# A change to a kernel

A Trainium2 kernel in raw Bass. Each change is traced through the code before it is run; then its result is given, and at the end why.

## The inputs

From the reference program:

~~~python
kernel_name = 'mk_cond_resid_d1_seqx_r4_1c5ae6'
~~~

The reference program's inputs, by name, type and shape:

~~~text
x: float32 [128, 64, 256]
cond_1024: float32 [128, 256]
L0_cond_w_q: float32 [256, 256]
L0_cond_b_q: float32 [256]
L0_cond_w_k: float32 [256, 256]
L0_cond_b_k: float32 [256]
L0_cond_w_v: float32 [256, 256]
L0_cond_b_v: float32 [256]
L0_cond_w_o: float32 [256, 256]
L0_cond_b_o: float32 [256]
L0_cond_w_f1: float32 [256, 1024]
L0_cond_b_f1: float32 [1024]
L0_cond_w_f2: float32 [1024, 256]
L0_cond_b_f2: float32 [256]
L0_cond_w_ada: float32 [256, 1536]
L0_cond_b_ada: float32 [1536]
~~~

## The kernel

This version passes the check below. Parts that the changes do not touch are left out, as marked.

~~~python
import math
from contextlib import ExitStack
import numpy as np
import concourse.bass as bass
from concourse import mybir
F32 = mybir.dt.float32
BF16 = mybir.dt.bfloat16
F16 = mybir.dt.float16
ALU = mybir.AluOpType
ACT = mybir.ActivationFunctionType
AX = mybir.AxisListType
P = 128
EPS = 1e-7
EPS2 = 1e-14
LN_TINY = 1e-18
LN_EPS = 1e-6
MAX_ARG = float(np.float32(1.0 - 1e-5))
AM = 0.5 * math.log((1 + MAX_ARG) / (1 - MAX_ARG))
QK_UP = 64.0
SERIES_BELOW = 0.25
def _beta(a, b):
    return math.exp(math.lgamma(a) + math.lgamma(b) - math.lgamma(a + b))
def after(eng, sem, count):
    if isinstance(count, int) and count <= 0:
        return
    eng.wait_ge(sem, count)
def build(nc, x, cond, w_q, b_q, w_k, b_k, w_v, b_v, w_o, b_o, w_f1, b_f1, w_f2, b_f2, w_ada, b_ada, out):
    B, S, D = x.shape
    FF = w_f1.shape[1]
    H = 16
    HD = D // H
    C = D // P
    FC = FF // P
    TB = P // S
    T = B // TB
    HALF = T // 2
    RATIO = _beta(HD / 2, 0.5) / _beta(D / 2, 0.5)
    G = H // 2
    VW = HD + 1
    NF = 3 * H + 3
    SCALE = 1.0 / math.sqrt(HD)
    assert TB == 2 and C == 2 and H == 16 and HD == 16
    with ExitStack() as ctx:
        def sb(name, shape, dt=F32):
            return ctx.enter_context(nc.sbuf_tensor(name, shape, dt))
        def ps(name, shape):
            return ctx.enter_context(nc.psum_tensor(name, shape, F32))
        def sem(name):
            return ctx.enter_context(nc.semaphore(name))
        mod_dram = nc.dram_tensor("mod_rows", (B, 3 * D), F32).ap()
        mod2_dram = nc.dram_tensor("mod2_rows", (T // 2, TB, 2, 2 * D), F32).ap()
        gate2_dram = nc.dram_tensor("gate2_rows", (T // 2, TB, 2, D), F32).ap()
        x_all = sb("x_all", [P, T, D])
        g_all = sb("g_all", [P, T, D])
        flat = g_all[:, :, :].rearrange("p t d -> p (t d)")
        at = [0]
        def scratch(n):
            at[0] += n
            return flat[:, at[0] - n:at[0]]
# ... lines 60 to 73 left out
        OUT_COLS = slice(P, P + D)
        NORM_COLS = slice(0, 4, 3)
# ... lines 76 to 106 left out
        qkT = sb("qkT", [P, 2, G, P], F16)
# ... lines 108 to 128 left out
        xa = sb("xa", [P, 2, D])
        gates2 = (gate[:, :, :], bqkv[:, 0:2 * D].rearrange("p (j d) -> p j d", j=2))
        mod_b = sb("mod_b", [P, 2, 2 * D])
        mods2 = (mod[:, :, :], mod_b[:, :, :])
        qk4s = (qk4[:, :, :, :, :], mod_b[:, :, :].rearrange("p j n -> p (j n)").bitcast(F16).rearrange(
            "p (a h r d) -> p a h r d", a=2, h=H, r=4))
        lnx2 = (lnx, t)
        t2 = qkT[:, :, :, :].rearrange("p a g n -> p (a g n)").bitcast(F32).rearrange(
            "p (k j d) -> p k j d", k=2, j=2)
        t2T = qk4[:, :, :, :, :].rearrange("p a h r d -> p (a h r d)").bitcast(F32).rearrange(
            "p (k j c n) -> p k j c n", k=2, j=2, c=C)
        t2s = pT[:, :, :, :].rearrange("p e g n -> p (e g n)").rearrange("p (k j d) -> p k j d", k=2, j=2)
        bias_left = xa[:, :, :].rearrange("p j d -> p (j d)")
# ... lines 142 to 161 left out
        p_qkv = ps("p_qkv", [P, 1024])
        p_s = ps("p_s", [P, 1024])
        s_bank = [p_s[:, 0:512], p_s[:, 512:1024], p_o[:, 0:512], p_o[:, 512:1024]]
        cond_in = sem("cond_in"); wada_in = sem("wada_in"); bada_in = sem("bada_in")
        w1_in = sem("w1_in"); w2_in = sem("w2_in"); b1_in = sem("b1_in")
# ... lines 167 to 180 left out
        rt_ready = sem("rt_ready"); ln_rows = sem("ln_rows"); ct_ready = sem("ct_ready")
        tT_psum = sem("tT_psum"); tT_ready = sem("tT_ready")
        qkv_psum = sem("qkv_psum"); u_ready = sem("u_ready"); u_squared = sem("u_squared")
        heads_summed = sem("heads_summed"); rows_summed = sem("rows_summed"); roots_ready = sem("roots_ready"); rlim_ready = sem("rlim_ready")
        ln_taken = sem("ln_taken"); y0_ready = sem("y0_ready"); newton = sem("newton"); fac_ready = sem("fac_ready");
        qk_ready = sem("qk_ready"); high_ready = sem("high_ready"); low_ready = sem("low_ready"); again_ready = sem("again_ready"); v_ready = sem("v_ready")
        rows_begun = sem("rows_begun"); qkT_in = sem("qkT_in")
        s_psum = sem("s_psum"); p_ready = sem("p_ready")
        attend_begun = sem("attend_begun"); o_psum = sem("o_psum"); rden_ready = sem("rden_ready"); o_ready = sem("o_ready")
        oT_psum = sem("oT_psum"); oT_ready = sem("oT_ready")
        z_psum = sem("z_psum"); z_ready = sem("z_ready"); zg_ready = sem("zg_ready")
        xg_summed = sem("xg_summed"); z_squared = sem("z_squared"); zg_squared = sem("zg_squared")
        stats_kept = sem("stats_kept")
# ... lines 194 to 210 left out
        def row(k):
            if k >= 26:
                return bn[:, :, :].rearrange("p t k -> p (t k)")[:, (k - 26) * T:(k - 25) * T]
            return arrays[:, k, :]
        x_t = x.rearrange("(t b) s d -> (b s) t d", b=TB)
        out_t = out.rearrange("(t b) s d -> (b s) t d", b=TB)
        def bcast(vec, n):
            return vec.rearrange("(a n) -> a n", a=1).broadcast_to([P, n])
        def mod_row(i, b, lo, hi):
            return mod_dram[bass.ds(TB * i + b, 1), lo:hi].broadcast_to([S, hi - lo])
        def pair_row(dram, i, b):
            row_ = dram[bass.ds(i, 1), b, :, :].rearrange("a j n -> a (j n)")
            return row_.broadcast_to([S, row_.shape[-1]])
        L_A, L_B, L_C, L_D, L_E, L_H, L_L, L_G = 0, 1, 2, 3, 4, 5, 6, 7
        FIRST = 8
        M_A, M_Q, M_B, M_N, M_P, M_D, M_O = 0, 1, 2, 6, 7, 8, 9
        TURN = 8
        GROUP = 4
        TAIL = 3
        FIN_STEPS = 15
        def run_slots(eng, slot, first, items, slots):
            for s in range(first):
                slot(s // 2, s % 2)
            with eng.Fori(first // 2, items // 2) as h:
                slot(h, 0)
                slot(h, 1)
            for s in range(items, slots):
                slot(s // 2, s % 2)
        def count(n):
            return min(n, T) if isinstance(n, int) else n
        def run_tiles(eng, slot):
            run_slots(eng, slot, FIRST, T, T + L_G)
        def run_pairs(eng, slot):
            for s in range(HALF + M_O):
                slot(s // TURN, s % TURN)
        def on(h, off, lag, items=T):
            return not isinstance(h, int) or 0 <= 2 * h + off - lag < items
        def at_start(h, off):
            return isinstance(h, int) and h == 0 and off == 0
        def on2(h, off, lag):
            return not isinstance(h, int) or 0 <= TURN * h + off - lag < HALF
        def on_sum(h, off, lag):
            return not isinstance(h, int) or 0 <= TURN * h + off - lag < HALF - TAIL
        def group_at(h, off, lag):
            if (off - lag) % GROUP or not on2(h, off, lag):
                return None
            return (TURN // GROUP) * h + (off - lag) // GROUP
        def parity(off, lag):
            return ((off - lag) % TURN) // GROUP
        block = ctx.enter_context(nc.Block())
        @block.sync
        def _(sp):
# ... lines 263 to 276 left out
            def slot(h, off):
                if on(h, off, L_A):
                    i, k = 2 * h + off, off % 2
                    after(sp, t_ready, i - 1)
                    for b in range(TB):
                        sp.dma_start(mod[S * b:S * b + S, k, :], mod_row(i, b, 0, 2 * D)).then_inc(mod_in[k], 16)
                if on(h, off, L_H):
                    i, k = 2 * h + off - L_H, (off - L_H) % 2
                    sp.wait_ge(again_ready, 2 * i + 2)
                    after(sp, s_psum, i)
                    sp.sem_inc(rows_begun, 1)
                    sp.dma_start(qkT[:, :, :, :].rearrange("p a g n -> p (a g) n"),
                                 qk4s[k].rearrange("p a h r d -> p (a h r d)"), transpose=True).then_inc(qkT_in, 16)
                if on(h, off, L_L):
                    i, k = 2 * h + off - L_L, (off - L_L) % 2
                    after(sp, zg_ready, i - 1)
                    for b in range(TB):
                        sp.dma_start(gate[S * b:S * b + S, k, :], mod_row(i, b, 2 * D, 3 * D)).then_inc(gate_in[k], 16)
            run_tiles(sp, slot)
# ... lines 296 to 323 left out
        def _(pool):
# ... lines 325 to 341 left out
            def token_root(i, k):
                pool.wait_ge(t_squared, i + 1)
                after(pool, ct_ready, i - 1)
                pool.tensor_tensor(rt[:, k:k + 1], ss_t[:, k:k + 1], c_mhalf[:, 0:1], ALU.pow).then_inc(rt_ready, 1)
            def head_roots(i):
                pool.wait_ge(y0_ready, i + 1)
                pool.wait_ge(rows_summed, i + 1)
                after(pool, roots_ready, i)
                pool.tensor_tensor(nw[:, 0, :], y0[:, :], y0[:, :], ALU.mult).then_inc(newton, 1)
                pool.wait_ge(newton, 4 * i + 1)
                pool.tensor_tensor(nw[:, 1, :], nw[:, 0, :], hs[:, :], ALU.mult).then_inc(newton, 1)
                pool.wait_ge(newton, 4 * i + 2)
                pool.tensor_tensor(nw[:, 2, :], nw[:, 1, :], c_three[:, :], ALU.subtract).then_inc(newton, 1)
                pool.wait_ge(newton, 4 * i + 3)
                pool.tensor_tensor(nw[:, 3, :], nw[:, 2, :], y0[:, :], ALU.mult).then_inc(newton, 1)
                pool.wait_ge(newton, 4 * i + 4)
                after(pool, fac_ready, i)
                pool.tensor_tensor(roots[:, :], nw[:, 3, :], c_fac[:, :], ALU.mult).then_inc(roots_ready, 1)
            def scale_v(i, k):
                pool.wait_ge(fac_ready, i + 1)
                pool.wait_ge(ones_set, 1)
                after(pool, o_psum, i - 1)
                pool.tensor_tensor(v[:, k, :, 0:HD], u[:, k, 2 * D:3 * D].rearrange("p (h d) -> p h d", d=HD),
                                   fac[:, 2 * H:3 * H].unsqueeze(2).broadcast_to([P, H, HD]), ALU.mult).then_inc(v_ready, 1)
            def low_parts(i, k):
                pool.wait_ge(high_ready, i + 1)
                pool.wait_ge(qk_ready, 2 * i + 2)
                after(pool, qkT_in, 16 * (i - 1))
                big = qk4s[k]
                low = bass.AP(big.tensor, big.offset + 2 * HD, [[8 * H * HD, P], [4 * H * HD - HD, 2], [4 * HD, H], [1, HD]])
                pool.tensor_tensor(low, qk[:, :].rearrange("p (a h d) -> p a h d", a=2, d=HD), big[:, :, :, 0, :],
                                   ALU.subtract).then_inc(low_ready, 1)
            def keep_stats(i, k):
                pool.wait_ge(z_squared, i + 1)
                pool.wait_ge(zg_squared, i + 1)
                pool.wait_ge(xg_summed, i + 1)
                pool.tensor_copy(stats[:, bass.ds(i, 1), :].rearrange("p a n -> p (a n)"), st[:, k, :]).then_inc(stats_kept, 1)
            def slot(h, off):
                if on(h, off, L_C):
                    token_root(2 * h + off - L_C, (off - L_C) % 2)
                if on(h, off, L_E):
                    low_parts(2 * h + off - L_E, (off - L_E) % 2)
                    scale_v(2 * h + off - L_E, (off - L_E) % 2)
                if on(h, off, L_D):
                    head_roots(2 * h + off - L_D)
                if on(h, off, L_G):
                    keep_stats(2 * h + off - L_G, (off - L_G) % 2)
            run_tiles(pool, slot)
            def token_roots2(i):
                pool.wait_ge(t2_squared, 2 * i + 2)
                after(pool, ct2_ready, i)
                pool.tensor_tensor(rt2[:, :], ss2[:, :], c_mhalf[:, 0:2], ALU.pow).then_inc(rt2_ready, 1)
            def inner_roots(i):
                pool.wait_ge(hh_ready, i + 1)
                after(pool, ch_ready, i)
                pool.tensor_tensor(rh[:, :], hh[:, :], c_mhalf[:, 0:2], ALU.pow).then_inc(rh_ready, 1)
            def output_roots(g, q):
                pool.wait_ge(ff_squared, 2 * GROUP * g + 2 * GROUP)
                after(pool, fin_step, FIN_STEPS * (g - 1) + 1)
                pool.tensor_tensor(rf[:, :], fst[:, q, 0, :], c_mhalf[:, :], ALU.pow).then_inc(rf_ready, 1)
            def norm_roots(g):
                pool.wait_ge(fin_step, FIN_STEPS * g + 4)
                pool.tensor_tensor(ina[:, :], fin[:, 3, :], c_mhalf[:, :], ALU.pow).then_inc(ina_ready, 1)
            def slot2(h, off):
                slots = TURN * h + off
                if on2(h, off, M_B):
                    inner_roots(slots - M_B)
                if group_at(h, off, M_N) is not None:
                    output_roots(group_at(h, off, M_N), parity(off, M_N))
                if on2(h, off, M_A):
                    token_roots2(slots - M_A)
                if group_at(h, off, M_N) is not None:
                    norm_roots(group_at(h, off, M_N))
# ... lines 415 to 433 left out
        def _(act):
# ... lines 435 to 450 left out
            def rsq():
                asked[0] += 1
                act.wait_ge(vec_asks, asked[0])
                act.activation(row(W1_), row(W0), ACT.Ln).then_inc(ln_rows, 1)
                rsqs[0] += 1
                act.wait_ge(ln_rows, rsqs[0])
                act.activation(row(W2_), row(W1_), ACT.Exp, scale=-0.5).then_inc(act_answers, 1)
            def elementwise(f, src, dst):
                asked[0] += 1
                act.wait_ge(vec_asks, asked[0])
                act.activation(row(dst), row(src), f).then_inc(act_answers, 1)
# ... lines 462 to 469 left out
            for m in range(C):
                act.activation(wff[:, m, OUT_COLS], p_s[:, m * 512:m * 512 + D], ACT.Copy).then_inc(ffw_made, 1)
                act.activation(wff[:, m, 3 * P * m:3 * P * m + P], s_bank[2 + m][:, m * P:m * P + P], ACT.Copy).then_inc(ffw_made, 1)
            act.activation(wff[:, 0, 3 * P:4 * P], s_bank[2][:, P:2 * P], ACT.Copy, scale=2.0).then_inc(ffw_made, 1)
            act.activation(bias_left[0:3, OUT_COLS], p_oz[0:3, 0:D], ACT.Copy).then_inc(ffw_made, 1)
            act.activation(bias_left[0:3, :].rearrange("p (b n) -> p b n", n=P)[:, NORM_COLS, :],
                           p_oz[0:3, D:2 * D].rearrange("p (b n) -> p b n", n=P), ACT.Copy, scale=2.0).then_inc(ffw_made, 1)
            def high_parts(i, k):
                act.wait_ge(qk_ready, 2 * i + 2)
                after(act, qkT_in, 16 * (i - 1))
                act.activation(qk4s[k][:, :, :, 0, :], qk[:, :].rearrange("p (a h d) -> p a h d", a=2, d=HD), ACT.Copy).then_inc(high_ready, 1)
            def evac_oT(i):
                act.wait_ge(oT_psum, i + 1)
                after(act, z_psum, i)
                act.activation(oT[:, :, :, :].rearrange("p e b s -> p b e s"), p_oz[:, 0:D].rearrange("p (b e s) -> p b e s", b=TB, e=2),
                               ACT.Copy).then_inc(oT_ready, 1)
            def evac_tT(i, k):
                act.wait_ge(tT_psum, i + 1)
                after(act, qkv_psum, i - 1)
                act.activation(tT[:, k, :, :].rearrange("p c n -> p (c n)"), p_t[:, 0:D], ACT.Copy).then_inc(tT_ready, 1)
            def square_u(i, k):
                act.wait_ge(u_ready, i + 1)
                after(act, heads_summed, i)
                act.activation(usq[:, :], u[:, k, :], ACT.Square).then_inc(u_squared, 1)
            def square_t(i, k):
                act.wait_ge(t_ready, i + 1)
                after(act, rt_ready, i - 1)
                after(act, t_squared, i)
                act.activation(junk[:, 0, :], t[:, :], ACT.Square, accum_out=ss_t[:, k:k + 1]).then_inc(t_squared, 1)
            def inverse_norms(i):
                act.wait_ge(rows_summed, i + 1)
                after(act, y0_ready, i)
                act.activation(lnh[:, :], hs[:, :], ACT.Ln, bias=c_tiny[:, 0:1]).then_inc(ln_taken, 1)
                act.wait_ge(ln_taken, i + 1)
                after(act, roots_ready, i)
                act.activation(y0[:, :], lnh[:, :], ACT.Exp, scale=-0.5).then_inc(y0_ready, 1)
            def square_z(i, k):
                act.wait_ge(z_ready, i + 1)
                after(act, stats_kept, i - 1)
                after(act, z_squared, i)
                act.activation(junk[:, 1, :], z[:, :], ACT.Square, accum_out=st[:, k, 0:1]).then_inc(z_squared, 1)
            def square_zg(i, k):
                act.wait_ge(zg_ready, i + 1)
                after(act, zg_squared, i)
                act.activation(junk[:, 2, :], g_all[:, bass.ds(i, 1), :].rearrange("p a d -> p (a d)"),
                               ACT.Square, accum_out=st[:, k, 3:4]).then_inc(zg_squared, 1)
            def exp_scores(i):
                act.wait_ge(s_psum, i + 1)
                after(act, o_psum, i)
                act.activation(pT[:, :, :, :].rearrange("p e g n -> p (e g n)"), p_s[:, :],
                               ACT.Exp, scale=SCALE / (QK_UP * QK_UP)).then_inc(p_ready, 1)
            def slot(h, off):
                if on(h, off, L_D):
                    square_u(2 * h + off - L_D, (off - L_D) % 2)
                if on(h, off, L_B):
                    evac_tT(2 * h + off - L_B, (off - L_B) % 2)
                if on(h, off, L_G):
                    square_z(2 * h + off - L_G, (off - L_G) % 2)
                if on(h, off, L_E):
                    high_parts(2 * h + off - L_E, (off - L_E) % 2)
                if on(h, off, L_A):
                    square_t(2 * h + off - L_A, (off - L_A) % 2)
                if on(h, off, L_D):
                    inverse_norms(2 * h + off - L_D)
                if on(h, off, L_L):
                    evac_oT(2 * h + off - L_L)
                if on(h, off, L_H):
                    exp_scores(2 * h + off - L_H)
                if on(h, off, L_G):
                    square_zg(2 * h + off - L_G, (off - L_G) % 2)
            run_tiles(act, slot)
            def scale_x(i, j):
                n = 2 * i + j
                after(act, x1_ready, n - 1)
                act.activation(xa[:, j, :], x_all[:, bass.ds(n, 1), :].rearrange("p a d -> p (a d)"), ACT.Copy,
                               scale=arrays[:, ALPHA, bass.ds(n, 1)]).then_inc(xa_ready, 1)
# ... lines 546 to 555 left out
            def square_t2(i, j, k):
                n = 2 * i + j
                act.wait_ge(t2_ready, n + 1)
                after(act, rt2_ready, i)
                after(act, t2_squared, n - 1)
                act.activation(junk2[:, 0, j, :], t2[:, k, j, :], ACT.Square, accum_out=ss2[:, j:j + 1]).then_inc(t2_squared, 1)
            def clip_rows(i, j, k):
                act.wait_ge(ct2_ready, i + 1)
                after(act, qf_ready, 2 * (i - 1))
                after(act, t2T_psum, i - 1)
                act.activation(t2s[:, k, j, :], t2[:, k, j, :], ACT.Copy, scale=ct2[:, k, j:j + 1]).then_inc(t2s_ready, 1)
            def evac_t2T(i, k):
                act.wait_ge(t2T_psum, i + 1)
                after(act, ff_psum, 2 * (i - 1))
                act.activation(t2T[:, k, :, :, :].rearrange("p j c n -> p (j c n)"), p_t[:, :], ACT.Copy).then_inc(t2T_ready, 1)
            def square_ff(i, j, q, col):
                n = 2 * i + j
                act.wait_ge(ff_ready, n + 1)
                after(act, ff_squared, n - 1)
                act.activation(junk2[:, 1, j, :], ff[:, j, :], ACT.Square, accum_out=fst[:, q, 0, col + j:col + j + 1]).then_inc(ff_squared, 1)
            def square_fg(i, j, r, q, col):
                n = 2 * i + j
                act.wait_ge(fg_ready, n + 1)
                after(act, fg_squared, n - 1)
                act.activation(junk2[:, 2, j, :], fgs[r][:, j, :], ACT.Square, accum_out=fst[:, q, 1, col + j:col + j + 1]).then_inc(fg_squared, 1)
            def tanh_norm(g):
                act.wait_ge(fin_step, FIN_STEPS * g + 5)
                act.activation(th[:, :], fin[:, 4, :], ACT.Tanh).then_inc(th_ready, 1)
            def diagonals(i, k, q, col, g):
                act.wait_ge(al2_ready, g + 1)
                act.wait_ge(be2_ready, g + 1)
                after(act, out_psum, i - 1)
                for j in range(2):
                    for n, fac2 in enumerate((al2, be2)):
                        act.activation(diags[k][j][n], ident[:, :], ACT.Copy, scale=fac2[:, q, col + j:col + j + 1]).then_inc(diag_ready, 1)
            def evac_out(i, k):
                act.wait_ge(out_psum, i + 1)
                act.activation(x_all[:, bass.ds(2 * i, 2), :].rearrange("p a d -> p (a d)"), s_bank[2 + k][:, :], ACT.Copy).then_inc(out_ready, 1)
# ... lines 594 to 623 left out
        def _(pe):
# ... lines 625 to 631 left out
            for k in range(FC // 2):
                after(pe, w1T_made, k - 1)
                for m in range(4):
                    fc, c = 2 * k + m // 2, m % 2
                    mm = pe.transpose(s_bank[2 + k % 2][:, m * P:m * P + P], w1[:, c, fc * P:fc * P + P], ident[:, :])
                mm.then_inc(w1T_psum, 1)
            pe.wait_ge(wada_in, 16)
            pe.wait_ge(scale_plus, 2)
# ... lines 640 to 642 left out
            for n, bank in enumerate((p_qkv[:, 0:512], p_qkv[:, 512:1024], p_oz[:, :])):
                for c in range(C):
                    pe.matmul(bank, condT[:, c, :], wada[:, c, n * 512:n * 512 + 512], start=c == 0, stop=False)
                mm = pe.matmul(bank, one_row, bada[:, n * 512:n * 512 + 512], start=False, stop=True)
            mm.then_inc(ada_psum, 1)
            pe.wait_ge(w1T_made, FC // 2)
            pe.wait_ge(w2_in, 16)
            pe.wait_ge(b1rep_made, 2)
            pe.wait_ge(ada_made, 2)
            def inner_sum(dst, lhs, rhs):
                for fc in range(FC):
                    mm = pe.matmul(dst, lhs(fc), rhs(fc), start=fc == 0, stop=fc == FC - 1)
                return mm
# ... lines 656 to 665 left out
            def transpose_t(i):
                pe.wait_ge(t_ready, i + 1)
                after(pe, tT_ready, i)
                for c in range(C):
                    mm = pe.transpose(p_t[:, c * P:c * P + P], t[:, c * P:c * P + P], ident[:, :])
                mm.then_inc(tT_psum, 1)
            def output_waits(i):
                pe.wait_ge(o_ready, i + 1)
                after(pe, z_ready, i)
            def transpose_o(i):
                for b in range(TB):
                    mm = pe.transpose(p_oz[:, b * P:b * P + P], o[:, b, :, :].rearrange("p g d -> p (g d)"), ident[:, :])
                mm.then_inc(oT_psum, 1)
            def project_o(i):
                pe.wait_ge(oT_ready, i + 1)
                for c in range(C):
                    mm = pe.matmul(p_oz[:, 0:D], oT[:, c, :, :].rearrange("p b s -> p (b s)"), wo[:, c, :], start=c == 0, stop=c == C - 1)
                mm.then_inc(z_psum, 1)
            def scores_wait(i):
                pe.wait_ge(qkT_in, 16 * i + 16)
                after(pe, p_ready, i)
            def scores(i):
                for g in range(G):
                    for e in range(2):
                        rows = slice(64 * e, 64 * e + 64)
                        for b in range(TB):
                            tok = slice(S * b, S * b + S)
                            col = 512 * e + S * g
                            mm = pe.matmul(p_s[tok, col:col + S], qkT[rows, 1, g, tok], qkT[rows, 0, g, tok], start=True, stop=True,
                                           skip_group_check=True)
                mm.then_inc(s_psum, 1)
            def qkv(i, k, a):
                if a == 0:
                    pe.wait_ge(tT_ready, i + 1)
                    after(pe, u_ready, i)
                for c in range(C):
                    mm = pe.matmul(p_qkv[:, a * D:a * D + D], tT[:, k, c, :], wqkv[:, c, a * D:a * D + D], start=c == 0, stop=c == C - 1)
                return mm
            def attend(i, k):
                pe.wait_ge(p_ready, i + 1)
# ... lines 706 to 708 left out
                for g in range(G):
                    for b in range(TB):
                        keys = slice(S * b, S * b + S)
                        for e in range(2):
                            col = 512 * b + g * VW
                            mm = pe.matmul(p_o[S * e:S * e + S, col:col + VW], pT[keys, e, g, :], v[keys, k, 2 * g + e, :],
                                           start=True, stop=True, skip_group_check=True)
                mm.then_inc(o_psum, 1)
            def slot(h, off):
                if isinstance(h, int) and 2 * h + off == 2:
                    pe.wait_ge(ffw_made, 8)
                if on(h, off, L_B):
# ... lines 721 to 726 left out
                    attend(2 * h + off - L_L, (off - L_L) % 2)
                if on(h, off, L_C):
                    qkv(i, k, 2).then_inc(qkv_psum, 1)
                if on(h, off, L_L):
                    output_waits(2 * h + off - L_L)
                if on(h, off, L_H):
                    scores_wait(2 * h + off - L_H)
                if on(h, off, L_L):
                    transpose_o(2 * h + off - L_L)
                if on(h, off, L_H):
                    scores(2 * h + off - L_H)
                if on(h, off, L_L):
                    project_o(2 * h + off - L_L)
            run_tiles(pe, slot)
            def transpose_t2(i, k):
                pe.wait_ge(t2s_ready, 2 * i + 2)
                after(pe, t2T_ready, i)
                for m in range(4):
                    mm = pe.transpose(p_t[:, m * P:m * P + P], t2s[:, k, m // 2, (m % 2) * P:(m % 2) * P + P], ident[:, :])
                mm.then_inc(t2T_psum, 1)
            def inner_start(i, k):
                after(pe, qf_ready, 2 * (i - 1))
                after(pe, ff_ready, 2 * (i - 1))
                for j in range(2):
                    pe.matmul((p_qkv, p_s)[k][:, 512 * j:512 * j + 512], ones16[:, :], ff_bias[:, :], start=True, stop=False)
            def inner(i, j, k):
                pe.wait_ge(t2T_ready, i + 1)
                for c in range(C):
                    mm = pe.matmul((p_qkv, p_s)[k][:, 512 * j + c * P:512 * j + 512], t2T[:, k, j, c, :], wff[:, c, c * P:2 * D],
                                   start=False, stop=c == C - 1)
                mm.then_inc(ff_psum, 1)
            def add_up(i, k, r):
                pe.wait_ge(diag_ready, 4 * i + 4)
                pe.wait_ge(fg_ready, 2 * i + 2)
                after(pe, out_ready, i - 1)
                for j in range(2):
                    acc = s_bank[2 + k][:, j * D:j * D + D]
                    xt, x1 = (big[:, bass.ds(2 * i + j, 1), :].rearrange("p a d -> p (a d)") for big in (x_all, g_all))
                    pe.matmul(acc, ident[:, :], xt, start=True, stop=False)
                    pe.matmul(acc, diags[k][j][0], x1, start=False, stop=False)
                    mm = pe.matmul(acc, diags[k][j][1], fgs[r][:, j, :], start=False, stop=True)
                mm.then_inc(out_psum, 1)
            def slot2(h, off):
                slots = TURN * h + off
                if on_sum(h, off, M_O):
                    add_up(slots - M_O, (off - M_O) % 2, (off - M_O) % TURN)
                if on2(h, off, M_Q):
                    i, k = slots - M_Q, (off - M_Q) % 2
                    transpose_t2(i, k)
                    inner_start(i, k)
                    for j in range(2):
                        inner(i, j, k)
# ... lines 779 to 782 left out
        def _(dve):
# ... lines 784 to 800 left out
            def step(ins):
                ins.then_inc(vec_step, 1)
                steps[0] += 1
                dve.wait_ge(vec_step, steps[0])
            def tt(dst, a, b, f):
                step(dve.tensor_tensor(row(dst), row(a), row(b), f))
            def ts(dst, a, s1, f1_, s2=None, f2_=None):
                if f2_ is None:
                    step(dve.tensor_scalar(row(dst), row(a), s1, None, f1_))
                else:
                    step(dve.tensor_scalar(row(dst), row(a), s1, s2, f1_, f2_))
            def stt(dst, a, s1, b, f1_, f2_):
                step(dve.scalar_tensor_tensor(out=row(dst), in0=row(a), scalar=s1, in1=row(b), op0=f1_, op1=f2_))
            def ask():
                dve.drain().then_inc(vec_asks, 1)
                asks[0] += 1
            def take():
                dve.wait_ge(act_answers, asks[0])
            def take_rsq(dst):
                take()
                tt(W3, W2_, W2_, ALU.mult)
                stt(W3, W3, -0.5, W0, ALU.mult, ALU.mult)
                stt(dst, W3, 1.5, W2_, ALU.add, ALU.mult)
            def log_map_argument():
                take_rsq(W4)
                tt(W5, W0, W4, ALU.mult)
                ts(W5, W5, MAX_ARG, ALU.min)
                ts(W6, W5, -1.0, ALU.mult, 1.0, ALU.add)
                step(dve.reciprocal(row(W6), row(W6)))
                stt(W7, W5, 1.0, W6, ALU.add, ALU.mult)
                ask()
            def log_map_series():
                tt(W9, W5, W5, ALU.mult)
                ts(W10, W9, 1.0 / 15, ALU.mult)
                for m in (13, 11, 9, 7, 5, 3):
                    stt(W10, W10, 1.0 / m, W9, ALU.add, ALU.mult)
                stt(W10, W10, 1.0, W5, ALU.add, ALU.mult)
                tt(W10, W10, W4, ALU.mult)
            def log_map_norm(var):
                take()
                stt(W8, W8, 0.5, W4, ALU.mult, ALU.mult)
                tt(W10, W10, W8, ALU.subtract)
                stt(W10, W5, SERIES_BELOW, W10, ALU.is_lt, ALU.mult)
                tt(W12, W8, W10, ALU.add)
                tt(W0, W12, W12, ALU.mult)
                stt(W0, var, 0.0, W0, ALU.max, ALU.mult)
                ts(W0, W0, LN_EPS, ALU.add)
                ask()
            def scale_of_norm(dst):
                take_rsq(W4)
                tt(dst, W12, W4, ALU.mult)
            def tile_of(big, i):
                return big[:, bass.ds(i, 1), :].rearrange("p a d -> p (a d)")
            def modulate(i, k, half):
                dve.wait_ge(mod_in[k], 32 * half + 32)
                after(dve, t_ready, i)
                dve.scalar_tensor_tensor(out=lnx[:, :], in0=tile_of(x_all, i), scalar=arrays[:, MEAN, bass.ds(i, 1)],
                                         in1=mod[:, k, D:2 * D], op0=ALU.subtract, op1=ALU.mult).then_inc(ln_half, 1)
# ... lines 859 to 898 left out
            def shift_t(i, k):
                dve.wait_ge(ln_half, i + 1)
                after(dve, tT_psum, i)
                after(dve, t_squared, i)
                dve.scalar_tensor_tensor(out=t[:, :], in0=lnx[:, :], scalar=arrays[:, R1, bass.ds(i, 1)],
                                         in1=mod[:, k, 0:D], op0=ALU.mult, op1=ALU.add).then_inc(t_ready, 1)
            def clip_t(i, k):
                dve.wait_ge(rt_ready, i + 1)
                after(dve, u_ready, i - 1)
                dve.tensor_scalar(ct[:, k:k + 1], rt[:, k:k + 1], AM, 1.0, ALU.mult, ALU.min).then_inc(ct_ready, 1)
            def project(i, k):
                dve.wait_ge(qkv_psum, i + 1)
                dve.wait_ge(ct_ready, i + 1)
                after(dve, qk_ready, 2 * i - 2)
                after(dve, v_ready, i - 1)
                after(dve, u_squared, i - 1)
                dve.scalar_tensor_tensor(out=u[:, k, :], in0=p_qkv[:, 0:3 * D], scalar=ct[:, k:k + 1],
                                         in1=bqkv[:, :], op0=ALU.mult, op1=ALU.add).then_inc(u_ready, 1)
            def sum_squares(i):
                dve.wait_ge(u_squared, i + 1)
                after(dve, roots_ready, i)
                dve.tensor_reduce(hs[:, 0:3 * H], usq[:, :].rearrange("p (a d) -> p a d", d=HD), AX.X, ALU.add).then_inc(heads_summed, 1)
            def sum_rows(i):
                dve.wait_ge(heads_summed, i + 1)
                dve.tensor_reduce(hs[:, 3 * H:NF], hs[:, 0:3 * H].rearrange("p (a h) -> p a h", h=H), AX.X, ALU.add).then_inc(rows_summed, 1)
            def softmax_sums(i):
                dve.wait_ge(o_psum, i + 1)
                after(dve, o_ready, i)
                dve.reciprocal(rden[:, :, :], p_oh[:, :, :, HD]).then_inc(rden_ready, 1)
            def normalise(i):
                dve.wait_ge(rden_ready, i + 1)
                after(dve, oT_psum, i)
                dve.tensor_tensor(o[:, :, :, :], p_oh[:, :, :, 0:HD],
                                  rden[:, :, :].unsqueeze(3).broadcast_to([P, TB, G, HD]), ALU.mult).then_inc(o_ready, 1)
            def add_bo(i):
                dve.wait_ge(z_psum, i + 1)
                after(dve, z_squared, i)
                after(dve, zg_ready, i)
                dve.tensor_tensor(z[:, :], p_oz[:, 0:D], bo[:, :], ALU.add).then_inc(z_ready, 1)
            def gate_z(i, k, half):
                dve.wait_ge(z_ready, i + 1)
                dve.wait_ge(gate_in[k], 32 * half + 32)
                after(dve, stats_kept, i - 1)
                dve.scalar_tensor_tensor(out=tile_of(g_all, i), in0=z[:, :], scalar=1.0, in1=gate[:, k, :],
                                         op0=ALU.mult, op1=ALU.mult, accum_out=st[:, k, 1:2]).then_inc(zg_ready, 1)
            def dot_x(i, k):
                dve.wait_ge(zg_ready, i + 1)
                after(dve, xg_summed, i)
                dve.scalar_tensor_tensor(out=junk[:, 3, :], in0=tile_of(x_all, i), scalar=1.0, in1=tile_of(g_all, i),
                                         op0=ALU.mult, op1=ALU.mult, accum_out=st[:, k, 2:3]).then_inc(xg_summed, 1)
            def limit(i):
                dve.wait_ge(roots_ready, i + 1)
                after(dve, fac_ready, i)
                dve.tensor_tensor(rlim[:, :], roots[:, 3 * H:NF], c_lim[:, :], ALU.min).then_inc(rlim_ready, 1)
            def factors(i):
                dve.wait_ge(rlim_ready, i + 1)
                after(dve, qk_ready, 2 * i)
                after(dve, v_ready, i)
                dve.tensor_tensor(fac[:, :].rearrange("p (a h) -> p a h", a=3),
                                  roots[:, 0:3 * H].rearrange("p (a h) -> p a h", a=3),
                                  rlim[:, :].unsqueeze(2).broadcast_to([P, 3, H]), ALU.min).then_inc(fac_ready, 1)
            def scale_qk(i, k):
                dve.wait_ge(fac_ready, i + 1)
                after(dve, low_ready, i)
                for a in range(2):
                    part = slice(a * D, a * D + D)
                    dve.tensor_tensor(qk[:, part].rearrange("p (h d) -> p h d", d=HD), u[:, k, part].rearrange("p (h d) -> p h d", d=HD),
                                      fac[:, a * H:a * H + H].unsqueeze(2).broadcast_to([P, H, HD]), ALU.mult).then_inc(qk_ready, 1)
            def repeat_parts(i, k):
                dve.wait_ge(high_ready, i + 1)
                dve.wait_ge(low_ready, i + 1)
                after(dve, qkT_in, 16 * (i - 1))
                q4, k4 = (qk4s[k][:, a, :, :, :].rearrange("p h (y z) d -> p h y z d", y=2) for a in range(2))
                dve.tensor_copy(q4[:, :, :, 1, :], q4[:, :, :, 0, :]).then_inc(again_ready, 1)
                dve.tensor_copy(k4[:, :, 1, :, :], k4[:, :, 0, :, :]).then_inc(again_ready, 1)
            def slot(h, off):
                if on(h, off, L_E):
                    limit(2 * h + off - L_E)
                if on(h, off, L_A) and not at_start(h, off):
                    modulate(2 * h + off - L_A, (off - L_A) % 2, h + (off - L_A) // 2)
                if on(h, off, L_E):
                    factors(2 * h + off - L_E)
                    scale_qk(2 * h + off - L_E, (off - L_E) % 2)
                if on(h, off, L_A):
                    shift_t(2 * h + off - L_A, (off - L_A) % 2)
# ... lines 984 to 987 left out
                    softmax_sums(2 * h + off - L_L)
                if on(h, off, L_C):
                    clip_t(2 * h + off - L_C, (off - L_C) % 2)
                if on(h, off, L_L):
                    normalise(2 * h + off - L_L)
                if on(h, off, L_E):
                    repeat_parts(2 * h + off - L_E, (off - L_E) % 2)
                if on(h, off, L_C):
                    project(2 * h + off - L_C, (off - L_C) % 2)
                if on(h, off, L_G):
                    gate_z(2 * h + off - L_G, (off - L_G) % 2, h + (off - L_G) // 2)
                    dot_x(2 * h + off - L_G, (off - L_G) % 2)
                if isinstance(h, int) and 2 * h + off == T + L_L - 1:
                    split_ff_bias()
                if on(h, off, L_L):
# ... lines 1003 to 1005 left out
            def first_sum(i, j):
                n = 2 * i + j
                dve.wait_ge(xa_ready, n + 1)
                g = tile_of(g_all, n)
                dve.scalar_tensor_tensor(out=g, in0=g, scalar=arrays[:, BETA, bass.ds(n, 1)], in1=xa[:, j, :],
                                         op0=ALU.mult, op1=ALU.add).then_inc(x1_ready, 1)
            def scale_t2(i, j, k, half):
                n = 2 * i + j
                dve.wait_ge(mod2_in[k], 32 * half + 32)
                dve.wait_ge(x1_ready, n + 1)
                after(dve, t2_ready, n - 1)
                dve.scalar_tensor_tensor(out=lnx2[j][:, :], in0=tile_of(g_all, n), scalar=arrays[:, MEAN1, bass.ds(n, 1)],
                                         in1=mods2[k][:, j, D:2 * D], op0=ALU.subtract, op1=ALU.mult).then_inc(ln2_half, 1)
            dve.wait_ge(stats_kept, T)
# ... lines 1020 to 1074 left out
            def shift_t2(i, j, k):
                n = 2 * i + j
                dve.wait_ge(ln2_half, n + 1)
                after(dve, t2s_ready, n - 3)
                after(dve, t2_squared, n - 3)
                dve.scalar_tensor_tensor(out=t2[:, k, j, :], in0=lnx2[j][:, :], scalar=arrays[:, R2, bass.ds(n, 1)],
                                         in1=mods2[k][:, j, 0:D], op0=ALU.mult, op1=ALU.add).then_inc(t2_ready, 1)
            def clip_t2(i, k):
                dve.wait_ge(rt2_ready, i + 1)
                after(dve, t2s_ready, 2 * (i - 1))
                dve.tensor_scalar(ct2[:, k, :], rt2[:, :], AM, 1.0, ALU.mult, ALU.min).then_inc(ct2_ready, 1)
            def inner_square(i, j, k):
                n = 2 * i + j
                dve.wait_ge(ff_psum, n + 1)
                after(dve, qf_ready, n - 1)
                after(dve, hh_ready, i)
                dve.scalar_tensor_tensor(out=junk2[:, 3, j, :].rearrange("p (b n) -> p b n", n=P), in0=(p_qkv, p_s)[k][:, 512 * j:512 * j + 512].rearrange("p (b n) -> p b n", n=P)[:, NORM_COLS, :],
                                         scalar=1.0, in1=t2s[:, k, j, :].rearrange("p (b n) -> p b n", n=P), op0=ALU.mult, op1=ALU.mult,
                                         accum_out=qf[:, j:j + 1]).then_inc(qf_ready, 1)
            def inner_norm(i):
                dve.wait_ge(qf_ready, 2 * i + 2)
                after(dve, rh_ready, i)
                dve.tensor_scalar(hh[:, :], qf[:, :], bb[:, 0:1], 0.0, ALU.add, ALU.max).then_inc(hh_ready, 1)
            def inner_factors(i):
                dve.wait_ge(rh_ready, i + 1)
                after(dve, ff_ready, 2 * i)
                dve.tensor_scalar(ch[:, :], rh[:, :], AM, 1.0, ALU.mult, ALU.min).then_inc(ch_ready, 1)
            def mlp_output(i, j, k):
                n = 2 * i + j
                dve.wait_ge(ch_ready, i + 1)
                after(dve, ff_squared, n - 1)
                after(dve, fg_ready, n - 1)
                dve.scalar_tensor_tensor(out=ff[:, j, :], in0=(p_qkv, p_s)[k][:, 512 * j + P:512 * j + P + D], scalar=ch[:, j:j + 1],
                                         in1=b2[:, :], op0=ALU.mult, op1=ALU.add).then_inc(ff_ready, 1)
            def gate_mlp(i, j, k, r, half):
                n = 2 * i + j
                dve.wait_ge(ff_ready, n + 1)
                dve.wait_ge(gate2_in[k], 32 * half + 32)
                after(dve, out_psum, i - (TURN - 1))
                dve.tensor_tensor(fgs[r][:, j, :], ff[:, j, :], gates2[k][:, j, :], ALU.mult).then_inc(fg_ready, 1)
            def dot_x1(i, j, r, q, col):
                n = 2 * i + j
                dve.wait_ge(fg_ready, n + 1)
                after(dve, xf_summed, n - 1)
                dve.scalar_tensor_tensor(out=junk[:, j, :], in0=tile_of(g_all, n), scalar=1.0, in1=fgs[r][:, j, :],
                                         op0=ALU.mult, op1=ALU.mult, accum_out=fst[:, q, 2, col + j:col + j + 1]).then_inc(xf_summed, 1)
            def fin_op(g, k, ins):
                ins.then_inc(fin_step, 1)
                dve.wait_ge(fin_step, FIN_STEPS * g + (k + 1))
            def output_norms(g, q):
                dve.wait_ge(rf_ready, g + 1)
                dve.wait_ge(fg_squared, 2 * GROUP * g + 2 * GROUP)
                after(dve, th_ready, g)
                after(dve, ina_ready, g)
                cf, f = fin[:, 0, :], lambda k: fin[:, k, :]
                fin_op(g, 0, dve.tensor_scalar(cf, rf[:, :], AM, 1.0, ALU.mult, ALU.min))
                fin_op(g, 1, dve.tensor_tensor(f(1), cf, cf, ALU.mult))
                fin_op(g, 2, dve.tensor_tensor(f(2), f(1), fst[:, q, 1, :], ALU.mult))
                fin_op(g, 3, dve.tensor_scalar(f(3), f(2), EPS2, None, ALU.add))
            def output_root(g):
                dve.wait_ge(ina_ready, g + 1)
                fin_op(g, 4, dve.tensor_tensor(fin[:, 4, :], fin[:, 3, :], ina[:, :], ALU.mult))
# ... lines 1137 to 1157 left out
            def tail_sums(i):
                dve.wait_ge(al2_ready, HALF // GROUP)
                dve.wait_ge(be2_ready, HALF // GROUP)
                q, r, col = (i // GROUP) % 2, i % TURN, 2 * (i % GROUP)
                for j in range(2):
                    n, half_sum = 2 * i + j, 2 * (i - (HALF - TAIL)) + j
                    dve.scalar_tensor_tensor(out=tile_of(g_all, n), in0=tile_of(g_all, n), scalar=al2[:, q, col + j:col + j + 1],
                                             in1=tile_of(x_all, n), op0=ALU.mult, op1=ALU.add).then_inc(tail_half, 1)
                    dve.wait_ge(tail_half, half_sum + 1)
                    dve.scalar_tensor_tensor(out=tile_of(x_all, n), in0=fgs[r][:, j, :], scalar=be2[:, q, col + j:col + j + 1],
                                             in1=tile_of(g_all, n), op0=ALU.mult, op1=ALU.add).then_inc(tail_ready, 1)
            def slot2(h, off):
                slots = TURN * h + off
# ... lines 1171 to 1208 left out
_WEIGHTS = ["w_q", "b_q", "w_k", "b_k", "w_v", "b_v", "w_o", "b_o", "w_f1", "b_f1", "w_f2", "b_f2", "w_ada", "b_ada"]
_INS = ["x", "cond_1024"] + ["L0_cond_" + n for n in _WEIGHTS]
def kernel(**inputs):
# ... lines 1212 to 1215 left out
    for name in _INS:
        a = np.ascontiguousarray(inputs[name])
        arrays[f"in_{name}"] = a
        args.append(nc.dram_tensor(f"in_{name}", a.shape, mybir.dt.from_np(a.dtype), kind="ExternalInput").ap())
    out = nc.dram_tensor("out", inputs["x"].shape, F32, kind="ExternalOutput").ap()
# ... lines 1221 to 1224 left out
~~~

## The check

Each version is built for the chip and then run in the instruction-level simulator with its race detector on. The run must end, and the outputs must be finite and agree with the reference within bounds. A version can fail by a data race, a semaphore race, a deadlock, NaN or inf, wrong values, a read of memory that it has not written, or a refusal by the build. The simulator fills memory that was never written with NaN and refuses most reads of bytes that still belong to an earlier tile.

## Change 1, to the kernel above

~~~diff
--- before.py
+++ after.py
@@ -132,6 +132,8 @@
         mods2 = (mod[:, :, :], mod_b[:, :, :])
         qk4s = (qk4[:, :, :, :, :], mod_b[:, :, :].rearrange("p j n -> p (j n)").bitcast(F16).rearrange(
             "p (a h r d) -> p a h r d", a=2, h=H, r=4))
+        qkTs = (qkT[:, :, :, :], g_all[:, T - 4:T, :].rearrange("p t d -> p (t d)").bitcast(F16).rearrange(
+            "p (a g n) -> p a g n", a=2, g=G))
         lnx2 = (lnx, t)
         t2 = qkT[:, :, :, :].rearrange("p a g n -> p (a g n)").bitcast(F32).rearrange(
             "p (k j d) -> p k j d", k=2, j=2)
@@ -184,7 +186,7 @@
         heads_summed = sem("heads_summed"); rows_summed = sem("rows_summed"); roots_ready = sem("roots_ready"); rlim_ready = sem("rlim_ready")
         ln_taken = sem("ln_taken"); y0_ready = sem("y0_ready"); newton = sem("newton"); fac_ready = sem("fac_ready");
         qk_ready = sem("qk_ready"); high_ready = sem("high_ready"); low_ready = sem("low_ready"); again_ready = sem("again_ready"); v_ready = sem("v_ready")
-        rows_begun = sem("rows_begun"); qkT_in = sem("qkT_in")
+        rows_begun = sem("rows_begun"); qkT_in = [sem(f"qkT_in{k}") for k in range(2)]
         s_psum = sem("s_psum"); p_ready = sem("p_ready")
         attend_begun = sem("attend_begun"); o_psum = sem("o_psum"); rden_ready = sem("rden_ready"); o_ready = sem("o_ready")
         oT_psum = sem("oT_psum"); oT_ready = sem("oT_ready")
@@ -247,6 +249,8 @@
             return not isinstance(h, int) or 0 <= 2 * h + off - lag < items
         def at_start(h, off):
             return isinstance(h, int) and h == 0 and off == 0
+        def last_tile(h, off, lag):
+            return isinstance(h, int) and 2 * h + off - lag == T - 1
         def on2(h, off, lag):
             return not isinstance(h, int) or 0 <= TURN * h + off - lag < HALF
         def on_sum(h, off, lag):
@@ -283,10 +287,11 @@
                 if on(h, off, L_H):
                     i, k = 2 * h + off - L_H, (off - L_H) % 2
                     sp.wait_ge(again_ready, 2 * i + 2)
-                    after(sp, s_psum, i)
+                    if last_tile(h, off, L_H):
+                        sp.wait_ge(s_psum, i)
                     sp.sem_inc(rows_begun, 1)
-                    sp.dma_start(qkT[:, :, :, :].rearrange("p a g n -> p (a g) n"),
-                                 qk4s[k].rearrange("p a h r d -> p (a h r d)"), transpose=True).then_inc(qkT_in, 16)
+                    sp.dma_start(qkTs[0 if last_tile(h, off, L_H) else k].rearrange("p a g n -> p (a g) n"),
+                                 qk4s[k].rearrange("p a h r d -> p (a h r d)"), transpose=True).then_inc(qkT_in[k], 16)
                 if on(h, off, L_L):
                     i, k = 2 * h + off - L_L, (off - L_L) % 2
                     after(sp, zg_ready, i - 1)
@@ -363,10 +368,10 @@
                 after(pool, o_psum, i - 1)
                 pool.tensor_tensor(v[:, k, :, 0:HD], u[:, k, 2 * D:3 * D].rearrange("p (h d) -> p h d", d=HD),
                                    fac[:, 2 * H:3 * H].unsqueeze(2).broadcast_to([P, H, HD]), ALU.mult).then_inc(v_ready, 1)
-            def low_parts(i, k):
+            def low_parts(i, k, half):
                 pool.wait_ge(high_ready, i + 1)
                 pool.wait_ge(qk_ready, 2 * i + 2)
-                after(pool, qkT_in, 16 * (i - 1))
+                after(pool, qkT_in[k], 16 * half)
                 big = qk4s[k]
                 low = bass.AP(big.tensor, big.offset + 2 * HD, [[8 * H * HD, P], [4 * H * HD - HD, 2], [4 * HD, H], [1, HD]])
                 pool.tensor_tensor(low, qk[:, :].rearrange("p (a h d) -> p a h d", a=2, d=HD), big[:, :, :, 0, :],
@@ -380,7 +385,7 @@
                 if on(h, off, L_C):
                     token_root(2 * h + off - L_C, (off - L_C) % 2)
                 if on(h, off, L_E):
-                    low_parts(2 * h + off - L_E, (off - L_E) % 2)
+                    low_parts(2 * h + off - L_E, (off - L_E) % 2, h + (off - L_E) // 2)
                     scale_v(2 * h + off - L_E, (off - L_E) % 2)
                 if on(h, off, L_D):
                     head_roots(2 * h + off - L_D)
@@ -474,9 +479,9 @@
             act.activation(bias_left[0:3, OUT_COLS], p_oz[0:3, 0:D], ACT.Copy).then_inc(ffw_made, 1)
             act.activation(bias_left[0:3, :].rearrange("p (b n) -> p b n", n=P)[:, NORM_COLS, :],
                            p_oz[0:3, D:2 * D].rearrange("p (b n) -> p b n", n=P), ACT.Copy, scale=2.0).then_inc(ffw_made, 1)
-            def high_parts(i, k):
+            def high_parts(i, k, half):
                 act.wait_ge(qk_ready, 2 * i + 2)
-                after(act, qkT_in, 16 * (i - 1))
+                after(act, qkT_in[k], 16 * half)
                 act.activation(qk4s[k][:, :, :, 0, :], qk[:, :].rearrange("p (a h d) -> p a h d", a=2, d=HD), ACT.Copy).then_inc(high_ready, 1)
             def evac_oT(i):
                 act.wait_ge(oT_psum, i + 1)
@@ -526,7 +531,7 @@
                 if on(h, off, L_G):
                     square_z(2 * h + off - L_G, (off - L_G) % 2)
                 if on(h, off, L_E):
-                    high_parts(2 * h + off - L_E, (off - L_E) % 2)
+                    high_parts(2 * h + off - L_E, (off - L_E) % 2, h + (off - L_E) // 2)
                 if on(h, off, L_A):
                     square_t(2 * h + off - L_A, (off - L_A) % 2)
                 if on(h, off, L_D):
@@ -681,17 +686,17 @@
                 for c in range(C):
                     mm = pe.matmul(p_oz[:, 0:D], oT[:, c, :, :].rearrange("p b s -> p (b s)"), wo[:, c, :], start=c == 0, stop=c == C - 1)
                 mm.then_inc(z_psum, 1)
-            def scores_wait(i):
-                pe.wait_ge(qkT_in, 16 * i + 16)
+            def scores_wait(i, k, half):
+                pe.wait_ge(qkT_in[k], 16 * half + 16)
                 after(pe, p_ready, i)
-            def scores(i):
+            def scores(i, rows_of):
                 for g in range(G):
                     for e in range(2):
                         rows = slice(64 * e, 64 * e + 64)
                         for b in range(TB):
                             tok = slice(S * b, S * b + S)
                             col = 512 * e + S * g
-                            mm = pe.matmul(p_s[tok, col:col + S], qkT[rows, 1, g, tok], qkT[rows, 0, g, tok], start=True, stop=True,
+                            mm = pe.matmul(p_s[tok, col:col + S], rows_of[rows, 1, g, tok], rows_of[rows, 0, g, tok], start=True, stop=True,
                                            skip_group_check=True)
                 mm.then_inc(s_psum, 1)
             def qkv(i, k, a):
@@ -730,11 +735,11 @@
                 if on(h, off, L_L):
                     output_waits(2 * h + off - L_L)
                 if on(h, off, L_H):
-                    scores_wait(2 * h + off - L_H)
+                    scores_wait(2 * h + off - L_H, (off - L_H) % 2, h + (off - L_H) // 2)
                 if on(h, off, L_L):
                     transpose_o(2 * h + off - L_L)
                 if on(h, off, L_H):
-                    scores(2 * h + off - L_H)
+                    scores(2 * h + off - L_H, qkTs[0 if last_tile(h, off, L_H) else (off - L_H) % 2])
                 if on(h, off, L_L):
                     project_o(2 * h + off - L_L)
             run_tiles(pe, slot)
@@ -938,6 +943,8 @@
             def gate_z(i, k, half):
                 dve.wait_ge(z_ready, i + 1)
                 dve.wait_ge(gate_in[k], 32 * half + 32)
+                if i >= T - 4:
+                    dve.wait_ge(s_psum, T - 2)
                 after(dve, stats_kept, i - 1)
                 dve.scalar_tensor_tensor(out=tile_of(g_all, i), in0=z[:, :], scalar=1.0, in1=gate[:, k, :],
                                          op0=ALU.mult, op1=ALU.mult, accum_out=st[:, k, 1:2]).then_inc(zg_ready, 1)
@@ -964,10 +971,10 @@
                     part = slice(a * D, a * D + D)
                     dve.tensor_tensor(qk[:, part].rearrange("p (h d) -> p h d", d=HD), u[:, k, part].rearrange("p (h d) -> p h d", d=HD),
                                       fac[:, a * H:a * H + H].unsqueeze(2).broadcast_to([P, H, HD]), ALU.mult).then_inc(qk_ready, 1)
-            def repeat_parts(i, k):
+            def repeat_parts(i, k, half):
                 dve.wait_ge(high_ready, i + 1)
                 dve.wait_ge(low_ready, i + 1)
-                after(dve, qkT_in, 16 * (i - 1))
+                after(dve, qkT_in[k], 16 * half)
                 q4, k4 = (qk4s[k][:, a, :, :, :].rearrange("p h (y z) d -> p h y z d", y=2) for a in range(2))
                 dve.tensor_copy(q4[:, :, :, 1, :], q4[:, :, :, 0, :]).then_inc(again_ready, 1)
                 dve.tensor_copy(k4[:, :, 1, :, :], k4[:, :, 0, :, :]).then_inc(again_ready, 1)
@@ -991,7 +998,7 @@
                 if on(h, off, L_L):
                     normalise(2 * h + off - L_L)
                 if on(h, off, L_E):
-                    repeat_parts(2 * h + off - L_E, (off - L_E) % 2)
+                    repeat_parts(2 * h + off - L_E, (off - L_E) % 2, h + (off - L_E) // 2)
                 if on(h, off, L_C):
                     project(2 * h + off - L_C, (off - L_C) % 2)
                 if on(h, off, L_G):
~~~

### Trace

1. The diff, in order.
 - New `qkTs`: the old `qkT`, and `g_all[:, T - 4:T, :]` viewed as F16.
 - `qkT_in` becomes two semaphores, one per parity.
 - New `last_tile`, guarded by `isinstance(h, int)`.
 - SP transpose: `after(sp, s_psum, i)` goes, except on the last tile; the destination alternates, and the last tile uses `qkTs[0]`.
 - `low_parts`, `high_parts` and `repeat_parts` wait on `qkT_in[k]` at `16 * half`.
 - `scores_wait` uses `16 * half + 16`; `scores` reads `rows_of`.
 - `gate_z` gains `if i >= T - 4: dve.wait_ge(s_psum, T - 2)`.
 - The call sites pass the new arguments.

2. Shape of the alias. `qkT` is 2*8*128 F16 = 2048 elements = 4096 bytes per partition. Four tiles of D = 256 FP32 are 4*1024 = 4096 bytes. The view `(a g n)` fills this exactly. The tensor grows nothing. The transpose is issued from SP into SBUF with a 2-byte dtype and 128 partitions, which the Trainium skill's DMA page permits. PE reads F16 from SBUF. The operands are legal.

3. The values of `half`. `low_parts` for tile i has `half = h + (off - 4)//2`. Tile 0 (h=2, off=0): half 0, no wait. Tile 2 (h=3, off=0): half 1, `qkT_in[0]` >= 16, so tile 0's transpose has finished reading `qk4s[0]`. Tile 3 (h=3, off=1): (1-4)//2 = -2, half 1, parity 1. For scores with L_H=5, tile 1 is slot 6 (h=3, off=0): (0-5)//2 = -3, half 0, parity 1, wait 16. Tile T-1 is slot T+4: half T/2-1, wait 16*(T/2) on `qkT_in[1]`. SP also increments `qkT_in[1]` for that tile, although its destination is buffer 0. The counts agree.

4. Can two transposes in flight share one semaphore? Tile i+2 is issued only after `again_ready` 2(i+2)+2, whose `repeat_parts(i+2)` waited for all previous increments of `qkT_in[k]`. The Trainium skill's DMA page warns about mixed partial increments of DMAs in flight; here the earlier one has reached its full count first. Closed.

5. With the SP wait on `s_psum` gone, can transpose i overwrite rows that `scores(i-2)` still reads? On DVE, slot i+4 holds `softmax_sums(i-2)` before `repeat_parts(i)`. The former waits `o_psum` >= i-1, which `attend(i-2)` raises after `p_ready` >= i-1, and `exp_scores(i-2)` waits `s_psum` >= i-1. For tile 2, slot 6 contains `softmax_sums(0)`. SP then waits `again_ready` >= 2i+2, raised by copies behind that wait. So scores(i-2) is complete. The same holds inside the loop and in the last slots.

6. The last tile. T-1 goes to buffer 0, last used by T-2. SP waits `s_psum` >= T-1, meaning scores 0 to T-2 are complete. This is slot T+4, where h is an integer, so `last_tile` is true for both SP and PE. Closed.

7. Who else owns `g_all` tiles T-4 to T-1? `gate_z(i)` writes tile i. The last use of the second buffer is tile T-3, and completion of its scores is `s_psum` = T-2, exactly the value asked. `gate_z(T-4)` is in slot T+3 and scores(T-3) in slot T+2, whose DVE work is in slot T+1; no cycle arises there. `square_zg` and `dot_x` read only the tile just written.

8. Startup scratch also lies in `g_all`, allocated upward from column 0. Its extent is in left-out lines. The first write to the tail is tile 1 in slot 6, behind the PE's `ffw_made` wait of slot 2 through the chain of tiles. Part of `attend` is left out as well. The verdict does not lean on them.

9. How would the new `if` in `gate_z` behave inside a run-time loop? `run_slots` calls `slot(h, 0)` and `slot(h, 1)` under `with eng.Fori(first // 2, items // 2) as h`. There `h` is a run-time value, and the kernel's helpers test for this: `not isinstance(h, int) or ...` in `on`, `isinstance(count, int) and count <= 0` in `after`. With `i = 2 * h + off - L_G`, `i` would be an expression too. A Python `if` is decided once, when the instruction stream is traced, not per trip.

10. Intended range: if DVE's slots run so, the loop covers slots 8 to T-1, so `gate_z` tiles 1 to T-8, all below T-4. The correct decision in the loop is false. Comparisons of run-time values yield a condition for run-time branches, as in `If(rv < n)`, not a Python truth value. A condition object is ordinarily truthy, so `dve.wait_ge(s_psum, T - 2)` would be emitted in the loop body for both offsets.

11. First trip with that wait, taking a large T such as 64 as an example: slot 8, h=4, off=0, tile 1, DVE waits `s_psum` >= 62. At this point DVE has run `repeat_parts(4)` and has not run slot 9's `repeat_parts(5)`. SP therefore issues transposes only to tile 4, and PE can raise `s_psum` to 5 at most. DVE is in order and never reaches tile 5. PE and SP wait for later work of DVE, DVE on `s_psum`: a closed cycle. It is independent of the schedule.

12. Weighing. The double buffer, its counts and the alias hold: the riskiest access, the transpose into rows read two tiles earlier, is closed by `softmax_sums` before `repeat_parts`. The unguarded `if i >= T - 4` is the fault. If the expression type refuses truth testing, the kernel stops at build instead. The printed lines support the truthy reading more, so a hang in the first loop trip is forecast.

Verdict before the run: it deadlocks (chance of passing: 20 in 100).

### Result

The version passed the check. It also gave the right result on a Trainium2 chip.

## Why change 1 passed

A near version failed with a semaphore race:

~~~text
SemaphoreRace: SP (I-98) increments semaphore 165:qkT_in from 16 to 32 and is not ordered after PE (I-3067)'s wait for it >= 16, which can be met by SP (I-92) (incremented it to 16) and also by this update: on hardware the wait may pass after either.
~~~

From that version to this one (the hunks that bear on the fault; 6 others are left out):

~~~diff
--- before.py
+++ after.py
@@ -187,5 +187,5 @@
         ln_taken = sem("ln_taken"); y0_ready = sem("y0_ready"); newton = sem("newton"); fac_ready = sem("fac_ready");
         qk_ready = sem("qk_ready"); high_ready = sem("high_ready"); low_ready = sem("low_ready"); again_ready = sem("again_ready"); v_ready = sem("v_ready")
-        rows_begun = sem("rows_begun"); qkT_in = sem("qkT_in")
+        rows_begun = sem("rows_begun"); qkT_in = [sem(f"qkT_in{k}") for k in range(2)]
         s_psum = sem("s_psum"); p_ready = sem("p_ready")
         attend_begun = sem("attend_begun"); o_psum = sem("o_psum"); rden_ready = sem("rden_ready"); o_ready = sem("o_ready")
@@ -288,8 +288,9 @@
                     i, k = 2 * h + off - L_H, (off - L_H) % 2
                     sp.wait_ge(again_ready, 2 * i + 2)
-                    after(sp, s_psum, i if last_tile(h, off, L_H) else i - 1)
+                    if last_tile(h, off, L_H):
+                        sp.wait_ge(s_psum, i)
                     sp.sem_inc(rows_begun, 1)
                     sp.dma_start(qkTs[0 if last_tile(h, off, L_H) else k].rearrange("p a g n -> p (a g) n"),
-                                 qk4s[k].rearrange("p a h r d -> p (a h r d)"), transpose=True).then_inc(qkT_in, 16)
+                                 qk4s[k].rearrange("p a h r d -> p (a h r d)"), transpose=True).then_inc(qkT_in[k], 16)
                 if on(h, off, L_L):
                     i, k = 2 * h + off - L_L, (off - L_L) % 2
@@ -686,6 +687,6 @@
                     mm = pe.matmul(p_oz[:, 0:D], oT[:, c, :, :].rearrange("p b s -> p (b s)"), wo[:, c, :], start=c == 0, stop=c == C - 1)
                 mm.then_inc(z_psum, 1)
-            def scores_wait(i):
-                pe.wait_ge(qkT_in, 16 * i + 16)
+            def scores_wait(i, k, half):
+                pe.wait_ge(qkT_in[k], 16 * half + 16)
                 after(pe, p_ready, i)
             def scores(i, rows_of):
@@ -735,5 +736,5 @@
                     output_waits(2 * h + off - L_L)
                 if on(h, off, L_H):
-                    scores_wait(2 * h + off - L_H)
+                    scores_wait(2 * h + off - L_H, (off - L_H) % 2, h + (off - L_H) // 2)
                 if on(h, off, L_L):
                     transpose_o(2 * h + off - L_L)
~~~

The easiest break was the completion semaphore, because two transposes may now be in flight. In the near version both incremented one `qkT_in`. The message says SP's increment from 16 to 32 is not ordered after PE's wait for >= 16. Its `after(sp, s_psum, ... i - 1)` asked nothing at tile 1, so it protected the reused buffer from tile 2 on but left that count open. The original `after(sp, s_psum, i)` held tile 1 until `scores(0)`, behind PE's wait, was complete.

Here `.then_inc(qkT_in[k], 16)` puts tiles 0 and 1 on different semaphores. The next increment on the same one is for tile i+2. DVE runs `softmax_sums(i)` before `repeat_parts(i+2)`. The former waits on `o_psum`, behind `attend(i)`, `exp_scores(i)` and `scores(i)`, and so behind PE's `qkT_in[k]` wait. SP waits on `again_ready` for i+2. One chain orders both the count and the buffer.

Tile T-1 breaks the alternation by using `qkTs[0]`; `sp.wait_ge(s_psum, i)` covers it. The alias in `g_all` ends with tile T-3, and `dve.wait_ge(s_psum, T - 2)` holds its overwrite.

The rule comes from the message: a wait must not be meetable by a later increment that is ordered neither after the wait nor after the increments that the wait counts. The Trainium skill's DMA page supports it with one semaphore per in-flight slot.

The trace in hindsight. Step 10 went wrong. It assumed, unchecked, that `if i >= T - 4` is true for a loop value, step 11 built a hang on that guess, and step 12 wrongly named the `if` as the fault and said that the printed lines support the truthy reading more. The clean run rules out a loop wait that hangs. The printed lines fixed only the intended range: tiles below T-4 do not need the wait, and tiles T-4 to T-1 fall in slots T+3 to T+6; the left-out lines run all of DVE's slots in a Python `for`, where `i` is an integer and the guard is plain Python. A forecast resting on the code would have stopped there.

Step 4 checked that an earlier DMA on the same semaphore had reached its full count before the next one is issued, and that order alone makes the count safe. Step 5's chain through `softmax_sums` also puts PE's wait before the next increment, but was used only for the buffer. Steps 3, 6 and 7 stand as counted.

To carry over. When a DMA destination is double-buffered and the wait that kept one transfer in flight goes, check that the next increment of the semaphore is ordered after the consumer's wait or after the increments that the wait counts, separately from buffer reuse. Do not let a guess about how the builder evaluates a loop-value comparison decide the forecast.
